# A change to a kernel

A Trainium2 kernel in raw Bass. Each change is traced through the code before it is run; then its result is given, and at the end why.

## The inputs

From the reference program:

~~~python
kernel_name = 'mk_gnn_resnorm_d4_gnn_r32_dc1c43'
~~~

The reference program's inputs, by name, type and shape:

~~~text
x: float32 [3125, 32]
src: int32 [53125]
dst: int32 [53125]
edge_attr_2: float32 [53125, 2]
L0_gnn_W_gat: float32 [32, 128]
L0_gnn_attn_l: float32 [4, 32]
L0_gnn_attn_r: float32 [4, 32]
L0_gnn_W_ih: float32 [96, 128]
L0_gnn_W_hh: float32 [96, 32]
L0_gnn_b_ih: float32 [96]
L0_gnn_b_hh: float32 [96]
L1_gnn_lambda_max: float32 [1]
L1_gnn_cheb_W: float32 [96, 32]
L1_gnn_cheb_b: float32 [32]
L1_gnn_src_W: float32 [32, 32]
L1_gnn_src_b: float32 [32]
L1_gnn_dst_W: float32 [32, 32]
L1_gnn_dst_b: float32 [32]
L1_gnn_attn: float32 [1, 32]
L2_gnn_weight: float32 [4, 4, 32, 32]
L3_gnn_beta: float32 [1]
~~~

## The kernel

This version passes the check below. Parts that the changes do not touch are left out, as marked.

~~~python
from contextlib import ExitStack
import concourse.bass as bass
from concourse import mybir
F32 = mybir.dt.float32
I32 = mybir.dt.int32
BF16 = mybir.dt.bfloat16
F16 = mybir.dt.float16
ALU = mybir.AluOpType
ACT = mybir.ActivationFunctionType
X_AXIS = mybir.AxisListType.X
BIG = 1.0e30
TINY = 1.0e-30
SKIP = 1.0e6
LN_EPS = 1.0e-5
NORM_EPS = 1.0e-12
class Count:
    def __init__(self, n=0):
        self.n = n
        self.reg = None
        self.per = 0
    def up(self, k=1):
        self.n += k
        return self.at()
    def at(self, ahead=0):
        if self.reg is None:
            return self.n + ahead
        return self.reg * self.per + (self.n + ahead)
    def enter(self, reg, per):
        self.reg, self.per, self.first = reg, per, self.n
    def leave(self, turns):
        assert self.n - self.first == self.per, (self.n - self.first, self.per)
        self.n = self.first + self.per * turns
        self.reg = None
def gnn_kernel(nc, x, src, dst, edge_attr, W_gat, attn_l, attn_r, W_ih, W_hh, b_ih, b_hh,
               lambda_max, cheb_W, cheb_b, src_W, src_b, dst_W, dst_b, attn, weight, beta, out):
    N, D = x.shape
    E = src.shape[0]
    H = attn_l.shape[0]
    P = 128
    NP = 125
    J = N // NP
    T = E // NP
    L = 25
    CH = T // L
    TURNS = (CH - 5) // 2
    HG = D + 1
# ... lines 47 to 49 left out
    KV, KU = weight.shape[1], weight.shape[0]
    K2 = KU * KV
    CELLS = KU - 1
    CORNERS = 4
    YROW = CELLS * CELLS * CORNERS * D
    assert K2 * D == 512 and KU == KV == 4 and L == J and H * D == P
    assert N == NP * J and E == NP * T and T == CH * L and CH == 2 * TURNS + 5
    WIDTH = 2.0 / (KU - 1)
    assert KU == 4
    GT = 4
    GROUPS = [range(g, min(g + GT, J)) for g in range(0, J, GT)]
    MID = N // 2
    assert MID <= 2048
    BANK = 512
    LS = 5
    SLOTS = L // LS
    BLOCKS = J // LS
    ACT_HOT = [(c, t) for c in range(SLOTS) for t in range(LS) if t == 4]
    PE_COLS = {"gat": 7, "cheb0": 10, "cheb1": 10, "gatv2": 8, "agnn": 9}
    PE_MOST = max(PE_COLS.values())
    PG = 4
    SLOT = 16
    with ExitStack() as ctx:
        def sb(name, shape, dt=F32):
            return ctx.enter_context(nc.sbuf_tensor(name, shape, dt))
        def sem(name):
            return ctx.enter_context(nc.semaphore(name))
        def dram(name, shape, dt=F32):
            return nc.dram_tensor(name, shape, dt, kind="Internal").ap()
        tab0_dram = dram("tab0_dram", (N, W0))
        tab_cheb_dram = [dram("tab_cheb0_dram", (N, D)), dram("tab_cheb1_dram", (N, D))]
# ... lines 81 to 117 left out
        scan = sb("scan", [P, 2, L * C0])
        edges_d = sb("edges_d", [P, T * D])
# ... lines 120 to 124 left out
        prod = sb("prod", [NP, L, D])
# ... lines 126 to 132 left out
        X = sb("X", [NP, J, D])
        agg = sb("agg", [P, J, C0])
        aggn = sb("aggn", [NP, J, P])
        bigT = sb("bigT", [P, J * NP])
# ... lines 137 to 139 left out
        work = sb("work", [NP, J, D])
        work2 = sb("work2", [NP, J, D])
# ... lines 142 to 145 left out
        srcc = sb("srcc", [NP, SLOTS, LS])
        srcc_neg = sb("srcc_neg", [NP, SLOTS, LS])
        nodes16 = sb("nodes16", [NP, N], F16)
# ... lines 149 to 167 left out
        ps = ctx.enter_context(nc.psum_tensor("ps", [P, 8, 512], F32))
# ... lines 169 to 178 left out
        group_copied = sem("group_copied")
# ... lines 180 to 185 left out
        products_stored = [sem("products_stored0"), sem("products_stored1")]
# ... lines 187 to 215 left out
        sources_ready = sem("sources_ready")
        parts_ready = sem("parts_ready")
        onehot_ready = sem("onehot_ready")
        act_onehot_ready = sem("act_onehot_ready")
        half_hot_ready = sem("half_hot_ready")
        onehot_used = sem("onehot_used")
# ... lines 222 to 225 left out
        def nodes(a):
            return a.rearrange("(p j) c -> p (j c)", j=J)
# ... lines 228 to 243 left out
        PASSES = {
# ... lines 245 to 250 left out
        ORDER = list(PASSES)
        GATHERED = {name: HG if name == "agnn" else D + H if name == "gat" else D for name in PASSES}
        STACKS = {D: stacks[0:3 * D, 0:D], HG: stacks[0:3 * HG, D:D + HG],
                  D + H: stacks[0:3 * (D + H), D + HG:2 * D + HG + H]}
        def table_parts(name):
            w = GATHERED[name]
            return nodes16[:, :].bitcast(BF16)[:, 0:J * 3 * w].rearrange("p (j c) -> p j c", j=J)
        def flat2(t):
            return t[0:NP, :, :].rearrange("p a b -> p (a b)")
        def source_hots(name):
            if name == "gat":
                lots = [flat2(agg), flat2(aggn), bigT[0:NP, :], edges_d[0:NP, T * H + 3 * H * HG * L:],
                        flat2(work), flat2(work2)]
            elif name in ("cheb0", "cheb1"):
                lots = [edges_d[0:NP, :], flat2(agg)]
            else:
                lots = [flat2(agg), flat2(aggn), smallT[0:NP, :], scan[0:NP, 0, L * C1:], scan[0:NP, 1, L * C1:],
                        flat2(work), flat2(work2)]
            n = PE_COLS[name] * NP
            cut = [a.bitcast(BF16)[:, i * n:(i + 1) * n] for a in lots for i in range(2 * a.shape[1] // n)]
            return cut[0:J]
        def banks(name, b):
            n = PE_COLS[name]
            return [(3 * b + i, a, min(PG, n - a)) for i, a in enumerate(range(0, n, PG))]
        def scan_views(name):
            C = max(PASSES[name][4], 0) * HG or D
            free = edges_d[0:NP, T * H:] if name == "gat" else bigT[0:NP, :]
            z = [free[:, b * C * L:(b + 1) * C * L].rearrange("p (c t) -> p c t", t=L) for b in range(2)]
            return z, free[:, 2 * C * L:3 * C * L].rearrange("p (c t) -> p c t", t=L), C
        staged = edges_d[0:NP, 0:2 * LS * YROW].rearrange("p (b j c) -> p b j c", b=2, j=LS)
        slots = edges_d[:, 0:SLOTS * LS * CORNERS * D].rearrange("p (s c) -> p s c", s=SLOTS)
        at = 2 * LS * YROW
        basis = edges_d[0:NP, at:at + T * CORNERS].rearrange("p (t k) -> p t k", k=CORNERS)
        tents = bigT[0:NP, 0:4 * T].rearrange("p (d a t) -> p d a t", d=2, a=2)
        free = aggn[:, :, :].rearrange("p j c -> p (j c)")
        coord, cell, offset = (free[:, i * 2 * T:(i + 1) * 2 * T].rearrange("p (d t) -> p d t", d=2) for i in range(3))
        cell_i = free[:, 6 * T:7 * T].bitcast(I32)
        parts = agg[0:NP, :, :].rearrange("p j c -> p (j c)").bitcast(BF16)[:, 0:SLOTS * LS * 3 * D]\
            .rearrange("p (s t c) -> p s t c", s=SLOTS, t=LS)
        hots = [t.bitcast(BF16)[0:NP, i * N:(i + 1) * N]
                for t, i in [(scan[:, :, :].rearrange("p b c -> p (b c)"), 0),
                             (scan[:, :, :].rearrange("p b c -> p (b c)"), 1),
                             (scan[:, :, :].rearrange("p b c -> p (b c)"), 2),
                             (scan[:, :, :].rearrange("p b c -> p (b c)"), 3),
                             (bigT[:, :], 0), (bigT[:, :], 1)]]
        half_hot = hots[LS]
        with nc.Block() as block:
            @block.sync
            def _(sp):
                vec_sync, scanned = Count(), Count()
                gathered = [Count(), Count()]
                sp.dma_start(dst_i[:, :], dst_grid).then_inc(graph_loaded, SLOT)
                sp.dma_start(src_f[:, :].bitcast(I32), src_grid).then_inc(weights_loaded, SLOT)
                sp.dma_start(X[:, :, :].rearrange("p j c -> p (j c)"), nodes(x)).then_inc(x_loaded, SLOT)
                for t, a in [
                    (w_gat[:, :], W_gat),
                    (att_lr[:, 0, :], attn_l.rearrange("h f -> (h f)").partition_broadcast(D)),
                    (att_lr[:, 1, :], attn_r.rearrange("h f -> (h f)").partition_broadcast(D)),
# ... lines 309 to 334 left out
                def store_table(a, t):
                    sp.wait_ge(vec_for_sync, vec_sync.up())
                    sp.dma_start(nodes(a), t).then_inc(table_stored, SLOT)
                def load_edges(a, width, lots):
                    sp.wait_ge(scattered, lots * SLOT)
                    sp.dma_start(edges_d[:, 0:T * width], a.rearrange("(p t) c -> p (t c)", t=T))\
                        .then_inc(edges_in, SLOT)
# ... lines 342 to 345 left out
                    def load_sources(k, b, t0):
                        if hots_n.n and k == 0:
                            sp.wait_ge(source_hots_ready, hots_n.at())
                        if k >= 2:
                            sp.wait_ge(source_hots_ready, hots_n.at(-BLOCKS))
                        hots_n.up(BLOCKS)
                        n = PE_COLS[name]
                        sp.dma_start(src16[0:NP, b, 0:n * NP], srcT_dram[bass.ds(t0 + L - n, n), :]
                                     .rearrange("t p -> (t p)").partition_broadcast(NP)).then_inc(src16_in[b], SLOT)
                    def step(k, b, t0):
                        if gathered[b].n or k >= 2:
                            sp.wait_ge(rows_in[b], gathered[b].at())
                        sp.dma_start(idx[0:NP, b, :], src_grid[:, bass.ds(t0, L)]).then_inc(idx_in[b], SLOT)
                        gathered[b].up(SLOT * (L - PE_COLS[name]))
                        if k < CH - 1:
                            load_sources(k + 1, 1 - b, t0 + L)
                        if k >= 2:
                            store(b, t0 - 2 * L)
                    def store(b, t0):
                        sp.wait_ge(rows_turned, scanned.up())
                        sp.dma_start(grid[:, bass.ds(t0 * C, L * C)], scan[:, b, 0:L * C])\
                            .then_inc(scan_stored[b], SLOT)
# ... lines 368 to 375 left out
                TP = T // 5
# ... lines 377 to 389 left out
                for g in range(J // LS):
                    sp.wait_ge(group_copied, copied + (g + 1) * LS)
                    sp.dma_start(tab_y_dram.rearrange("(p j r) c -> p j (r c)", j=J, r=CELLS * CELLS)
                                 [:, g * LS:(g + 1) * LS, :], staged[:, g % 2, :, :])\
                        .then_inc(products_stored[g % 2], SLOT)
                    if g == 0:
                        sp.wait_ge(cells_made, 1)
                        sp.dma_start(cell_grid, cell_i).then_inc(cells_stored, SLOT)
                sp.wait_ge(cells_stored, SLOT)
                def load_indices(turn0, first):
                    for c in range(SLOTS):
                        if not first:
                            sp.wait_ge(slot_in[c], slot_n[c].up(SLOT * LS))
                        sp.dma_start(idx[0:NP, 0, c * LS:(c + 1) * LS], cell_grid[:, bass.ds(turn0 + c * LS, LS)])\
                            .then_inc(slot_idx_in[c], SLOT)
# ... lines 405 to 447 left out
                def gather(o, table, index, s):
                    pool.indirect_dma_start(o, None, table, bass.IndirectOffsetOnAxis(index, 0)).then_inc(s, SLOT)
                def scatter(table, index, rows_, last):
                    pool.indirect_dma_start(table, bass.IndirectOffsetOnAxis(index, 0), rows_, None,
                                            bounds_check=last, oob_is_err=False).then_inc(scattered, SLOT)
                    put.up(SLOT)
                def scatter_starts(a, c):
                    for j in range(J):
                        scatter(a, start_i[:, j:j + 1], scat[:, j, 0:c], E - 1)
# ... lines 457 to 459 left out
                    def step(k, b, t0):
                        pool.wait_ge(idx_in[b], loaded[b].up(SLOT))
                        if k >= 2:
                            pool.wait_ge(rows_used, used.up())
                        if fences.n:
                            pool.wait_ge(fence_done, fences.at())
                        pool.tensor_tensor(fence[:, b:b + 1], ones[:, 0:1], ones[:, 1:2], ALU.add)\
                            .then_inc(fence_done, 1)
                        fences.up()
                        for t in range(L - PE_COLS[name]):
                            gather(rows[:, b, t * width:(t + 1) * width], table, idx[:, b, t:t + 1], rows_in[b])
# ... lines 471 to 504 left out
                def gather_slot(c):
                    for t in range(LS):
                        gather(slots[:, c, t * CORNERS * D:(t + 1) * CORNERS * D], tab_y_dram,
                               idx[:, 0, c * LS + t:c * LS + t + 1], slot_in[c])
# ... lines 509 to 534 left out
            def _(pe):
                operand, group, copied = Count(), Count(), Count()
                def in_groups(product, groups=GROUPS):
                    for tiles in groups:
                        n = group.n
                        if n >= 2:
                            pe.wait_ge(group_copied, n - 1)
                        for a, j in enumerate(tiles):
                            ins = product(ps[:, n % 2, :], a, j)
                        ins.then_inc(group_in_psum, 1)
                        group.up()
                def all_copied():
                    pe.wait_ge(group_copied, group.n)
                def tile_T(t, j):
                    return t[:, j * NP:(j + 1) * NP]
# ... lines 550 to 598 left out
                def sum_into_sources():
                    hot, act_hot, part = Count(), Count(), Count()
                    def turn_of(begin, end):
                        for c in range(SLOTS):
                            pe.wait_ge(parts_ready, part.up())
                            for t in range(LS):
                                if (c, t) in ACT_HOT:
                                    pe.wait_ge(act_onehot_ready, act_hot.up())
                                else:
                                    pe.wait_ge(onehot_ready, hot.up())
                                for at in range(0, N, BANK):
                                    n = min(BANK, N - at)
                                    ins = pe.matmul(ps[0:3 * D, at // BANK, 0:n], parts[:, c, t, :],
                                                    hots[t][:, at:at + n], start=(begin and c == 0 and t == 0),
                                                    stop=(end and c == SLOTS - 1 and t == LS - 1))
                                ins.then_inc(onehot_used, 1)
                    turn_of(True, False)
                    with pe.Fori(0, CH - 2) as turn:
                        part.enter(turn, SLOTS)
                        act_hot.enter(turn, len(ACT_HOT))
                        hot.enter(turn, L - len(ACT_HOT))
                        turn_of(False, False)
                    for n in (part, act_hot, hot):
                        n.leave(CH - 2)
                    turn_of(False, True)
                pe.wait_ge(consts_made, 14)
# ... lines 625 to 629 left out
                TP = T // 5
# ... lines 631 to 658 left out
                def gates(bank, a, j):
                    pe.matmul(bank[0:NP, a * P:(a + 1) * P], tile_T(bigT, j), w_agg[:, :], start=True, stop=False)
                    return pe.matmul(bank[0:NP, a * P:(a + 1) * P], tile_T(smallT, j)[0:D + 1, :], w_x[:, :],
                                     start=False, stop=True)
# ... lines 663 to 690 left out
            def _(act):
                group, arg, value = Count(), Count(), Count()
                def copy_groups(place, source, func=ACT.Copy, groups=GROUPS):
                    for tiles in groups:
                        bank = ps[:, group.n % 2, :]
                        act.wait_ge(group_in_psum, group.up())
                        nc.scalar.activation(place(tiles), source(bank, len(tiles)), func)\
                            .then_inc(group_copied, 1)
                def apply(func, t):
                    act.wait_ge(vec_for_act, arg.up())
                    nc.scalar.activation(t, t, func).then_inc(act_for_vec, 1)
                    value.up()
                def columns(tiles):
                    return slice(tiles[0] * NP, (tiles[-1] + 1) * NP)
# ... lines 705 to 707 left out
                def copy_gathered(k, b, name):
                    width, w, n = PASSES[name][1], GATHERED[name], PE_COLS[name]
                    if filled.n or k >= 1:
                        act.wait_ge(rows_gathered, filled.at())
                    act.wait_ge(source_hots_used, hots_n.up(BLOCKS))
                    for bank, a, cols in banks(name, b):
                        ins = nc.scalar.activation(three[0:3 * w, a * NP:(a + cols) * NP],
# ... lines 715 to 718 left out
                    if k >= 2:
                        act.wait_ge(rows_used, filled.at(-1))
                    act.wait_ge(rows_gathered, filled.up())
                    nc.scalar.activation(
                        rows[0:NP, b, (L - n) * width:L * width].rearrange("p (t c) -> p t c", c=width)[:, :, 0:w],
# ... lines 724 to 726 left out
                def copy_next(k, b, name):
                    if k < CH - 1:
                        copy_gathered(k + 1, 1 - b, name)
                def turn_rows(k, b, C, z):
                    act.wait_ge(chunk_scanned, scanned.up())
                    if stored[b].n or k >= 2:
                        act.wait_ge(scan_stored[b], stored[b].at())
                    stored[b].up(SLOT)
                    rows_ = scan[0:NP, b, 0:L * C].rearrange("p (t c) -> p t c", c=C)
                    n = z.shape[1]
                    return rows_[:, :, 0:n], z.rearrange("p c t -> p t c"), rows_[:, :, n:C]
                def softmax_pass(name):
                    table, width, scan_dram, C, heads = PASSES[name]
                    z, keep, n = scan_views(name)
                    def step(k, b, t0):
                        gathered[b].up(SLOT * (L - PE_COLS[name]))
                        apply(ACT.Exp, rw[:, b, :, 0:heads, :])
                        act.wait_ge(act_for_vec, value.at())
                        nc.scalar.activation(
                            keep.rearrange("p (h g) t -> p h g t", g=HG)[:, :, :, 1:L],
# ... lines 747 to 758 left out
                def sum_pass(name):
                    z, keep, n = scan_views(name)
                    def step(k, b, t0):
                        act.wait_ge(rows_in[b], gathered[b].up(SLOT * (L - PE_COLS[name])))
                        act.wait_ge(rows_filled, filled.at())
                        nc.scalar.activation(z[b], rows[0:NP, b, 0:L * D].rearrange("p (t c) -> p c t", c=D),
                                             ACT.Copy).then_inc(rows_used, 1)
                        act.wait_ge(vec_for_act, arg.up())
                        nc.scalar.activation(keep[:, :, 1:L],
                                             samec[:, b, 1:L].unsqueeze(1).broadcast_to([NP, D, L - 1]),
# ... lines 769 to 777 left out
                def layer_norm():
                    apply(ACT.Sqrt, nodew[:, 7, :])
# ... lines 780 to 783 left out
                copy_groups(lambda tiles: aggn[:, tiles[0]:tiles[-1] + 1, :].rearrange("p j c -> p (j c)"),
                            lambda bank, n: bank[0:NP, 0:n * P])
                act.wait_ge(group_copied, group.n)
                nc.scalar.activation(aggn[:, :, 0:2 * D], aggn[:, :, 0:2 * D], ACT.Sigmoid).then_inc(act_for_vec, 1)
                value.up()
# ... lines 789 to 800 left out
                for j in range(J):
                    g = j // LS
                    if g >= 2 and j % LS == 0:
                        act.wait_ge(products_stored[g % 2], SLOT * (g // 2))
                    made_ = ps[0:NP, group.n % 2, :].rearrange("p (u v c) -> p u v c", u=KU, v=KV)
                    to = staged[:, g % 2, j % LS, :].rearrange("p (v u a c) -> p v u a c", v=CELLS, u=CELLS, a=2)
                    act.wait_ge(group_in_psum, group.up())
                    for v in range(CELLS):
                        for a in range(2):
                            ins = nc.scalar.activation(
                                to[:, v, :, a, :].rearrange("p u (b c) -> p u b c", b=2),
                                made_[:, a:a + CELLS, v:v + 2, :], ACT.Copy)
                    ins.then_inc(group_copied, 1)
                sources, half, hot_used = Count(), Count(), Count(-L)
                def one_hots(first):
                    act.wait_ge(sources_ready, sources.up())
                    if first:
                        act.wait_ge(nodes16_made, 1)
                    for c in range(SLOTS):
                        for t in range(LS):
                            hot_used.up()
                            if (c, t) not in ACT_HOT:
                                continue
                            if half.n:
                                act.wait_ge(act_onehot_ready, half.at())
                            nc.scalar.activation(half_hot, nodes16[:, :], ACT.Square,
                                                 bias=srcc_neg[:, c, t:t + 1]).then_inc(half_hot_ready, 1)
                            half.up()
                            act.wait_ge(half_hot_ready, half.at())
                            if not first or c:
                                act.wait_ge(onehot_used, hot_used.at(L - LS))
                            nc.scalar.activation(hots[t], half_hot, ACT.Relu, bias=1.0, scale=-1.0)\
                                .then_inc(act_onehot_ready, 1)
                one_hots(True)
                with act.Fori(0, CH - 1) as turn:
                    for c, per in ((sources, 1), (half, len(ACT_HOT)), (hot_used, L)):
                        c.enter(turn, per)
                    one_hots(False)
                copy_groups(lambda tiles: work2[:, tiles[0]:tiles[-1] + 1, :],
                            lambda bank, n: bank[0:NP, 0:n * D].rearrange("p (j c) -> p j c", j=n))
                layer_norm()
                apply(ACT.Sqrt, nodew[:, 7, :])
                softmax_pass("agnn")
                apply(ACT.Exp, nodew[:, 0:2, :])
                layer_norm()
            @block.vector
            def _(vec):
# ... lines 848 to 852 left out
                CUM, PREV, DEG, SOME, DINV, DSOME, MEAN, RSTD, RN, ROW, CNT, TMP, SELF = range(13)
                def per_node(slot):
                    return nodew[:, slot, :]
                def over(a, n):
                    return a.unsqueeze(len(a.shape)).broadcast_to(list(a.shape) + [n])
# ... lines 858 to 860 left out
                def start_hots(k, b, name):
                    making.update(row=0 if k < CH else J, b=b, hots=source_hots(name), n=PE_COLS[name] * NP)
                    if k < CH:
                        vec.wait_ge(src16_in[b], src16_n[b].up(SLOT))
                def more_hots(count=1):
                    for j in range(making["row"], min(making["row"] + count, J)):
                        if j % LS == 0 and not making.get("first"):
                            vec.wait_ge(source_hots_used, hots_n.at(1 - BLOCKS))
                        ins = vec.tensor_scalar(making["hots"][j], src16[0:NP, making["b"], 0:making["n"]],
                                                node_c[:, j:j + 1], None, ALU.is_equal)
                        if j % LS == LS - 1:
                            ins.then_inc(source_hots_ready, 1)
                            hots_n.up()
                        making["row"] = j + 1
                def settle():
                    more_hots()
                    vec.wait_ge(vec_done, own.up())
                vec.memset(scan[:, :, :], 0.0).then_inc(scan_cleared, 1)
                vec.memset(mended[:, :], 0.0)
                vec.memset(scat[:, :, :], 0.0)
# ... lines 881 to 949 left out
                TP = T // 5
# ... lines 951 to 1000 left out
                def fill_edges(width, at, filled=vec_done):
                    ed = edges_d[0:NP, 0:T * width].rearrange("p (t c) -> p t c", c=width)
                    vec.wait_ge(edges_in, edges_n.up(SLOT))
                    vec.wait_ge(first_in, first_n.up(SLOT))
                    vec.tensor_copy(ed[:, 0, :], first_row[0:NP, at:at + width]).then_inc(vec_done, 1)
                    settle()
                    for c in range(width):
                        ins = vec.tensor_tensor_scan(ed[:, :, c], same[:, :], ed[:, :, c], 0.0, ALU.mult, ALU.add)
                    ins.then_inc(filled, 1)
                    if filled is vec_done:
                        settle()
# ... lines 1012 to 1029 left out
                HOT_COUNTS = [(hots_n, 2 * BLOCKS), (filled, 2), (src16_n[0], SLOT), (src16_n[1], SLOT)]
                def start_scans(name):
                    z, keep, n = scan_views(name)
                    vec.memset(z[1][:, :, L - 1:L], 0.0)
                    vec.memset(keep[:, :, 0:1], 0.0)
                    vec.memset(mrun[:, 1, :, L:L + 1], -BIG).then_inc(vec_done, 1)
                    settle()
                def scan_chunk(z, keep, b):
                    flat = z[b].rearrange("p c t -> p (c t)")
                    vec.tensor_tensor_scan(flat, keep.rearrange("p c t -> p (c t)"), flat, 0.0,
                                           ALU.mult, ALU.add).then_inc(chunk_scanned, 1)
                    scanned.up()
# ... lines 1042 to 1126 left out
                def finish_sums():
                    vec.wait_ge(pe_for_vec, pe_n.up())
                    vec.wait_ge(local_in, local_n.up(SLOT))
                    vec.tensor_tensor(mended[0:NP, 0:D], local[0:NP, 0:D], ps[0:NP, 6, 0:D], ALU.add)\
                        .then_inc(vec_for_pool, 1)
                    vec.wait_ge(agg_in, agg_n.up(J * SLOT))
# ... lines 1133 to 1153 left out
                def divide(heads):
                    a = agg[0:NP, :, 0:heads * HG].rearrange("p j (h g) -> p j h g", g=HG)
                    rd = rden[:, :, 0:heads]
                    vec.tensor_scalar(rd, a[:, :, :, D], TINY, None, ALU.max).then_inc(vec_done, 1)
                    settle()
                    vec.reciprocal(rd, rd).then_inc(vec_done, 1)
                    settle()
                    vec.tensor_tensor(rd, rd, over(per_node(SOME), heads), ALU.mult).then_inc(vec_done, 1)
                    settle()
                    return a[:, :, :, 0:D], over(rd, D)
# ... lines 1164 to 1190 left out
                def gat_logits(r, t0):
                    ed = edges_d[0:NP, bass.ds(t0 * H, L * H)].rearrange("p (t h) -> p h t", h=H)
                    vec.tensor_tensor(logit[:, :, :], r[:, :, D:D + H].rearrange("p t h -> p h t"), ed, ALU.add)\
                        .then_inc(vec_done, 1)
                    settle()
                    vec.scalar_tensor_tensor(logit[:, :, :], logit[:, :, :], 0.2, logit[:, :, :], ALU.mult, ALU.max)\
                        .then_inc(vec_done, 1)
                    settle()
# ... lines 1199 to 1209 left out
                vec.wait_ge(act_for_vec, act_n.up())
                vec.tensor_tensor(work2[:, :, :], X[:, :, :], work[:, :, :], ALU.subtract).then_inc(vec_done, 1)
                settle()
                vec.tensor_tensor(work2[:, :, :], work2[:, :, :], aggn[:, :, D:2 * D], ALU.mult).then_inc(vec_done, 1)
                settle()
                vec.tensor_tensor(work[:, :, :], work[:, :, :], work2[:, :, :], ALU.add).then_inc(vec_done, 1)
                settle()
                vec.tensor_scalar(work2[:, :, :], work[:, :, :], 0.0, None, ALU.min).then_inc(vec_for_act, 1)
                vec.wait_ge(act_for_vec, act_n.up())
                vec.scalar_tensor_tensor(work[:, :, :], work[:, :, :], 0.0, work2[:, :, :], ALU.max, ALU.add)\
# ... lines 1220 to 1229 left out
                vec.tensor_tensor(work[:, :, :], agg[0:NP, :, 0:D], over(per_node(DSOME), D), ALU.mult)
                vec.tensor_scalar(work2[:, :, :], X[:, :, :], scal[:, 4:5], None, ALU.mult).then_inc(vec_done, 1)
                settle()
                vec.scalar_tensor_tensor(aggn[:, :, D:2 * D], work[:, :, :], scal[:, 3:4], work2[:, :, :],
# ... lines 1234 to 1244 left out
                vec.scalar_tensor_tensor(aggn[:, :, 2 * D:3 * D], work[:, :, :], scal[:, 5:6], work2[:, :, :],
                                         ALU.mult, ALU.add).then_inc(vec_for_pe, 1)
                vec.wait_ge(group_copied, group_n.up(3 * len(GROUPS)))
                vec.tensor_copy(tabD, aggn[:, :, 0:D]).then_inc(vec_for_sync, 1)
                vec.tensor_copy(scat[0:NP, :, :], aggn[:, :, D:2 * D]).then_inc(vec_for_sync, 1)
                begin_pass("gatv2", tabD, 5)
                fill_edges(D, 0)
                def gatv2_logits(r, t0):
                    ed = edges_d[0:NP, bass.ds(t0 * D, L * D)].rearrange("p (t c) -> p t c", c=D)
                    vec.tensor_tensor(prod[:, :, :], r, ed, ALU.add).then_inc(vec_done, 1)
                    settle()
                    vec.scalar_tensor_tensor(prod[:, :, :], prod[:, :, :], 0.2, prod[:, :, :], ALU.mult, ALU.max)\
                        .then_inc(vec_done, 1)
                    settle()
                    vec.tensor_tensor(prod[:, :, :], prod[:, :, :], att1[:, :].unsqueeze(1).broadcast_to([NP, L, D]),
                                      ALU.mult).then_inc(vec_done, 1)
                    settle()
                    vec.tensor_reduce(logit[:, 0, :], prod[:, :, :], X_AXIS, ALU.add).then_inc(vec_done, 1)
                    settle()
                softmax_pass("gatv2", gatv2_logits)
                num, rd = divide(1)
                vec.tensor_tensor(work[:, :, :], num[:, :, 0, :], rd[:, :, 0, :], ALU.mult).then_inc(vec_done, 1)
                settle()
                vec.tensor_tensor(X[:, :, :], X[:, :, :], work[:, :, :], ALU.add).then_inc(vec_done, 1)
                settle()
                layer_norm(vec_for_pe)
# ... lines 1271 to 1290 left out
                vec.tensor_scalar(tents, tents, -1.0, 1.0, ALU.mult, ALU.add).then_inc(vec_done, 1)
                settle()
                vec.tensor_scalar(tents, tents, 0.0, None, ALU.max).then_inc(vec_done, 1)
                settle()
                for a in range(2):
                    for b in range(2):
                        ins = vec.tensor_tensor(basis[:, :, 2 * a + b], tents[:, 0, a, :], tents[:, 1, b, :], ALU.mult)
                ins.then_inc(vec_done, 1)
                settle()
                for b in range(2):
                    vec.wait_ge(scan_stored[b], len(ORDER[:-1]) * SLOT * ((CH + 1 - b) // 2))
                slot_n = [Count() for c in range(SLOTS)]
                hot_used = Count(-LS)
                def spline_turn(t0, first):
                    if not first:
                        vec.wait_ge(onehot_ready, made.at())
                        vec.wait_ge(act_onehot_ready, act_made.at())
                    now = src_f[:, bass.ds(t0, L)]
                    vec.tensor_scalar(srcc[:, :, :].rearrange("p s t -> p (s t)"), now, 1.0, None, ALU.mult)
                    vec.tensor_scalar(srcc_neg[:, :, :].rearrange("p s t -> p (s t)"), now, -1.0, None, ALU.mult)\
                        .then_inc(sources_ready, 1)
                    for c in range(SLOTS):
                        slot = slots[0:NP, c, :].rearrange("p (t k f) -> p t k f", k=CORNERS, f=D)
                        msg = prod[:, c * LS:(c + 1) * LS, :]
                        vec.wait_ge(slot_in[c], slot_n[c].up(SLOT * LS))
                        vec.tensor_tensor(slot, slot, over(basis[:, bass.ds(t0 + c * LS, LS), :], D), ALU.mult)\
                            .then_inc(vec_done, 1)
                        settle()
                        vec.tensor_reduce(msg, slot.rearrange("p t k f -> p t f k"), X_AXIS, ALU.add)\
                            .then_inc(slot_used, 1)
                        slots_n.up()
                        vec.wait_ge(slot_used, slots_n.at())
                        high, mid, low = (parts[:, c, :, i * D:(i + 1) * D] for i in range(3))
                        vec.tensor_copy(high, msg).then_inc(vec_done, 1)
                        settle()
                        vec.tensor_tensor(msg, msg, high, ALU.subtract).then_inc(vec_done, 1)
                        settle()
                        vec.tensor_copy(mid, msg).then_inc(vec_done, 1)
                        settle()
                        vec.tensor_tensor(msg, msg, mid, ALU.subtract).then_inc(vec_done, 1)
                        settle()
                        vec.tensor_copy(low, msg).then_inc(parts_ready, 1)
                        for t in range(LS):
                            hot_used.up()
                            if (c, t) in ACT_HOT:
                                act_made.up()
                                continue
                            made.up()
                            if not first or c:
                                vec.wait_ge(onehot_used, hot_used.at())
                            vec.tensor_scalar(hots[t], nodes16[:, :], srcc[:, c, t:t + 1], None, ALU.is_equal)\
                                .then_inc(onehot_ready, 1)
                slots_n, made, act_made = Count(), Count(), Count()
                before = own.n
                vec.wait_ge(nodes16_made, 1)
                spline_turn(0, True)
                with vec.Fori(0, CH - 1) as turn:
                    per_turn = [(slots_n, SLOTS), (made, L - len(ACT_HOT)), (act_made, len(ACT_HOT)), (hot_used, L), (own, own.n - before)] + \
                        [(c, SLOT * LS) for c in slot_n]
                    for c, per in per_turn:
                        c.enter(turn, per)
                    spline_turn(turn * L + L, False)
                for c, per in per_turn:
                    c.leave(CH - 1)
                vec.wait_ge(onehot_used, T)
                vec.tensor_copy(bigT[0:3 * D, :], ps[0:3 * D, 0:7, :].rearrange("p n c -> p (n c)")[:, 0:N])\
                    .then_inc(vec_for_pe, 1)
                vec.wait_ge(group_copied, group_n.up(2 * len(GROUPS) + J))
                vec.tensor_tensor(X[:, :, :], X[:, :, :], work2[:, :, :], ALU.add).then_inc(vec_done, 1)
                settle()
                layer_norm()
                vec.tensor_tensor(work[:, :, :], X[:, :, :], X[:, :, :], ALU.mult).then_inc(vec_done, 1)
                settle()
                vec.tensor_reduce(per_node(RSTD), work[:, :, :], X_AXIS, ALU.add).then_inc(vec_for_act, 1)
                vec.wait_ge(act_for_vec, act_n.up())
                vec.tensor_scalar(per_node(RN), per_node(RSTD), NORM_EPS, None, ALU.max).then_inc(vec_done, 1)
# ... lines 1367 to 1373 left out
                vec.wait_ge(vec_for_sync, 7)
                vec.tensor_tensor(work[:, :, :], scat[0:NP, :, :], scat[0:NP, :, :], ALU.mult).then_inc(vec_done, 1)
                settle()
                vec.tensor_reduce(per_node(TMP), work[:, :, :], X_AXIS, ALU.add).then_inc(vec_done, 1)
                settle()
                vec.tensor_scalar(per_node(SELF), per_node(TMP), scal[:, 1:2], None, ALU.mult)
                begin_pass("agnn", tabG, 7)
                fill_edges(D, 0)
                def agnn_logits(r, t0):
                    ed = edges_d[0:NP, bass.ds(t0 * D, L * D)].rearrange("p (t c) -> p t c", c=D)
                    vec.tensor_tensor(prod[:, :, :], r[:, :, 0:D], ed, ALU.mult).then_inc(vec_done, 1)
                    settle()
                    vec.tensor_reduce(logit[:, 0, :], prod[:, :, :], X_AXIS, ALU.add).then_inc(vec_done, 1)
                    settle()
                    vec.scalar_tensor_tensor(logit[:, 0, :], logit[:, 0, :], scal[:, 1:2], r[:, :, D],
                                             ALU.mult, ALU.mult).then_inc(vec_done, 1)
                    settle()
# ... lines 1391 to 1402 left out
                vec.tensor_tensor(work2[:, :, :], X[:, :, :], over(nodew[:, 1, :], D), ALU.mult)
                vec.tensor_tensor(per_node(TMP), agg[0:NP, :, D], nodew[:, 0, :], ALU.mult).then_inc(vec_done, 1)
                settle()
                vec.tensor_tensor(work[:, :, :], work[:, :, :], work2[:, :, :], ALU.add)
# ... lines 1407 to 1411 left out
                settle()
                vec.tensor_tensor(work[:, :, :], work[:, :, :], over(per_node(TMP), D), ALU.mult).then_inc(vec_done, 1)
                settle()
                vec.scalar_tensor_tensor(work[:, :, :], work[:, :, :], 0.0, X[:, :, :], ALU.max, ALU.add)\
                    .then_inc(vec_done, 1)
                settle()
                vec.tensor_tensor(X[:, :, :], X[:, :, :], work[:, :, :], ALU.add).then_inc(vec_done, 1)
                settle()
                layer_norm(vec_for_sync)
_INS = ["x", "src", "dst", "edge_attr_2", "L0_gnn_W_gat", "L0_gnn_attn_l", "L0_gnn_attn_r", "L0_gnn_W_ih",
# ... lines 1422 to 1424 left out
def kernel(**inputs):
# ... lines 1426 to 1431 left out
    for name in _INS:
        a = np.ascontiguousarray(inputs[name])
        arrays[f"in_{name}"] = a
        args.append(nc.dram_tensor(f"in_{name}", a.shape, mb.dt.from_np(a.dtype), kind="ExternalInput").ap())
    shape = inputs["x"].shape
    out = nc.dram_tensor("out", shape, mb.dt.float32, kind="ExternalOutput").ap()
# ... lines 1438 to 1441 left out
~~~

## The check

Each version is built for the chip and then run in the instruction-level simulator with its race detector on. The run must end, and the outputs must be finite and agree with the reference within bounds. A version can fail by a data race, a semaphore race, a deadlock, NaN or inf, wrong values, a read of memory that it has not written, or a refusal by the build. The simulator fills memory that was never written with NaN and refuses most reads of bytes that still belong to an earlier tile.

## Change 1, to the kernel above

~~~diff
--- before.py
+++ after.py
@@ -65,7 +65,7 @@
     SLOTS = L // LS
     BLOCKS = J // LS
     ACT_HOT = [(c, t) for c in range(SLOTS) for t in range(LS) if t == 4]
-    PE_COLS = {"gat": 7, "cheb0": 10, "cheb1": 10, "gatv2": 8, "agnn": 9}
+    PE_COLS = {"gat": 8, "cheb0": 10, "cheb1": 10, "gatv2": 9, "agnn": 10}
     PE_MOST = max(PE_COLS.values())
     PG = 4
     SLOT = 16
@@ -260,9 +260,9 @@
         def source_hots(name):
             if name == "gat":
                 lots = [flat2(agg), flat2(aggn), bigT[0:NP, :], edges_d[0:NP, T * H + 3 * H * HG * L:],
-                        flat2(work), flat2(work2)]
+                        flat2(work), flat2(work2), flat2(prod)]
             elif name in ("cheb0", "cheb1"):
-                lots = [edges_d[0:NP, :], flat2(agg)]
+                lots = [edges_d[0:NP, :], flat2(agg), flat2(work), flat2(work2)]
             else:
                 lots = [flat2(agg), flat2(aggn), smallT[0:NP, :], scan[0:NP, 0, L * C1:], scan[0:NP, 1, L * C1:],
                         flat2(work), flat2(work2)]
@@ -287,13 +287,15 @@
         cell_i = free[:, 6 * T:7 * T].bitcast(I32)
         parts = agg[0:NP, :, :].rearrange("p j c -> p (j c)").bitcast(BF16)[:, 0:SLOTS * LS * 3 * D]\
             .rearrange("p (s t c) -> p s t c", s=SLOTS, t=LS)
-        hots = [t.bitcast(BF16)[0:NP, i * N:(i + 1) * N]
-                for t, i in [(scan[:, :, :].rearrange("p b c -> p (b c)"), 0),
-                             (scan[:, :, :].rearrange("p b c -> p (b c)"), 1),
-                             (scan[:, :, :].rearrange("p b c -> p (b c)"), 2),
-                             (scan[:, :, :].rearrange("p b c -> p (b c)"), 3),
-                             (bigT[:, :], 0), (bigT[:, :], 1)]]
-        half_hot = hots[LS]
+        NA = N + N % 2
+        def lay(t, at, count):
+            return [t.bitcast(BF16)[0:NP, at + i * NA:at + i * NA + N] for i in range(count)]
+        hots = [lay(scan[:, :, :].rearrange("p b c -> p (b c)"), 0, 4) + lay(bigT[:, :], 0, 1),
+                lay(edges_d[:, :], 2 * SLOTS * LS * CORNERS * D, LS)]
+        half_hot = lay(agg[:, :, :].rearrange("p j c -> p (j c)"), SLOTS * LS * 3 * D, 1)[0]
+        assert 2 * SLOTS * LS * CORNERS * D + LS * NA <= 2 * at
+        HOT_LAG = [1, 3] + [2] * (SLOTS - 2)
+        assert SLOTS % 2 == 1
         with nc.Block() as block:
             @block.sync
             def _(sp):
@@ -609,7 +611,7 @@
                                 for at in range(0, N, BANK):
                                     n = min(BANK, N - at)
                                     ins = pe.matmul(ps[0:3 * D, at // BANK, 0:n], parts[:, c, t, :],
-                                                    hots[t][:, at:at + n], start=(begin and c == 0 and t == 0),
+                                                    hots[c % 2][t][:, at:at + n], start=(begin and c == 0 and t == 0),
                                                     stop=(end and c == SLOTS - 1 and t == LS - 1))
                                 ins.then_inc(onehot_used, 1)
                     turn_of(True, False)
@@ -816,6 +818,8 @@
                     act.wait_ge(sources_ready, sources.up())
                     if first:
                         act.wait_ge(nodes16_made, 1)
+                        for b in range(2):
+                            act.wait_ge(products_stored[b], SLOT * ((J // LS + 1 - b) // 2))
                     for c in range(SLOTS):
                         for t in range(LS):
                             hot_used.up()
@@ -827,9 +831,9 @@
                                                  bias=srcc_neg[:, c, t:t + 1]).then_inc(half_hot_ready, 1)
                             half.up()
                             act.wait_ge(half_hot_ready, half.at())
-                            if not first or c:
-                                act.wait_ge(onehot_used, hot_used.at(L - LS))
-                            nc.scalar.activation(hots[t], half_hot, ACT.Relu, bias=1.0, scale=-1.0)\
+                            if not first or c >= HOT_LAG[c]:
+                                act.wait_ge(onehot_used, hot_used.at(L - HOT_LAG[c] * LS))
+                            nc.scalar.activation(hots[c % 2][t], half_hot, ACT.Relu, bias=1.0, scale=-1.0)\
                                 .then_inc(act_onehot_ready, 1)
                 one_hots(True)
                 with act.Fori(0, CH - 1) as turn:
@@ -1300,7 +1304,7 @@
                 for b in range(2):
                     vec.wait_ge(scan_stored[b], len(ORDER[:-1]) * SLOT * ((CH + 1 - b) // 2))
                 slot_n = [Count() for c in range(SLOTS)]
-                hot_used = Count(-LS)
+                hot_used = Count()
                 def spline_turn(t0, first):
                     if not first:
                         vec.wait_ge(onehot_ready, made.at())
@@ -1312,40 +1316,47 @@
                     for c in range(SLOTS):
                         slot = slots[0:NP, c, :].rearrange("p (t k f) -> p t k f", k=CORNERS, f=D)
                         msg = prod[:, c * LS:(c + 1) * LS, :]
+                        high, mid, low = (parts[:, c, :, i * D:(i + 1) * D] for i in range(3))
+                        def one_hot(t):
+                            hot_used.up()
+                            if (c, t) in ACT_HOT:
+                                act_made.up()
+                                return
+                            made.up()
+                            if not first or c >= HOT_LAG[c]:
+                                vec.wait_ge(onehot_used, hot_used.at(-HOT_LAG[c] * LS))
+                            vec.tensor_scalar(hots[c % 2][t], nodes16[:, :], srcc[:, c, t:t + 1], None, ALU.is_equal)\
+                                .then_inc(onehot_ready, 1)
                         vec.wait_ge(slot_in[c], slot_n[c].up(SLOT * LS))
                         vec.tensor_tensor(slot, slot, over(basis[:, bass.ds(t0 + c * LS, LS), :], D), ALU.mult)\
                             .then_inc(vec_done, 1)
+                        if c == 0:
+                            vec.wait_ge(sources_ready, sources_n.up())
+                        one_hot(0)
                         settle()
                         vec.tensor_reduce(msg, slot.rearrange("p t k f -> p t f k"), X_AXIS, ALU.add)\
                             .then_inc(slot_used, 1)
                         slots_n.up()
+                        one_hot(1)
                         vec.wait_ge(slot_used, slots_n.at())
-                        high, mid, low = (parts[:, c, :, i * D:(i + 1) * D] for i in range(3))
                         vec.tensor_copy(high, msg).then_inc(vec_done, 1)
+                        one_hot(2)
                         settle()
                         vec.tensor_tensor(msg, msg, high, ALU.subtract).then_inc(vec_done, 1)
+                        one_hot(3)
                         settle()
                         vec.tensor_copy(mid, msg).then_inc(vec_done, 1)
                         settle()
                         vec.tensor_tensor(msg, msg, mid, ALU.subtract).then_inc(vec_done, 1)
                         settle()
                         vec.tensor_copy(low, msg).then_inc(parts_ready, 1)
-                        for t in range(LS):
-                            hot_used.up()
-                            if (c, t) in ACT_HOT:
-                                act_made.up()
-                                continue
-                            made.up()
-                            if not first or c:
-                                vec.wait_ge(onehot_used, hot_used.at())
-                            vec.tensor_scalar(hots[t], nodes16[:, :], srcc[:, c, t:t + 1], None, ALU.is_equal)\
-                                .then_inc(onehot_ready, 1)
-                slots_n, made, act_made = Count(), Count(), Count()
+                        one_hot(4)
+                slots_n, made, act_made, sources_n = Count(), Count(), Count(), Count()
                 before = own.n
                 vec.wait_ge(nodes16_made, 1)
                 spline_turn(0, True)
                 with vec.Fori(0, CH - 1) as turn:
-                    per_turn = [(slots_n, SLOTS), (made, L - len(ACT_HOT)), (act_made, len(ACT_HOT)), (hot_used, L), (own, own.n - before)] + \
+                    per_turn = [(slots_n, SLOTS), (sources_n, 1), (made, L - len(ACT_HOT)), (act_made, len(ACT_HOT)), (hot_used, L), (own, own.n - before)] + \
                         [(c, SLOT * LS) for c in slot_n]
                     for c, per in per_turn:
                         c.enter(turn, per)
~~~

### Trace

1. The hunks, in the diff's order.
 - `PE_COLS`: gat 7 to 8, gatv2 8 to 9, agnn 9 to 10. This touches `source_hots`, `banks`, gather counts and `src16` widths.
 - `source_hots`: gat gains `flat2(prod)`; the cheb passes gain `work` and `work2`.
 - `hots` becomes two sets: `scan` plus `bigT`, and `edges_d`. `half_hot` moves to `agg`. `HOT_LAG = [1, 3, 2, 2, 2]` is new.
 - PE reads `hots[c % 2][t]`.
 - ACT adds waits on `products_stored` and takes its lag from `HOT_LAG`.
 - VectorE starts `hot_used` at 0, spreads the one-hots between the part splits, and waits on `sources_ready` through `sources_n`.

2. Shapes. `K2 * D == 512` with K2 = 16 gives D = 32, H = 4, HG = 33. L = J = 25 gives N = 3125, SLOTS = BLOCKS = 5 and YROW = 9·4·32 = 1152. `at` = 11520. `basis` needs 11520 + 4T ≤ 32T and CH is odd, so T ≥ 425. The values of C0 and C1 are in left-out lines. C0 must hold at least 4·33 = 132, and `turn_rows` has columns `n:C` beyond those. One extra column per head would give 136 and 34.

3. Does `cut[0:J]` still hold 25 entries? For gat, n = 1000. `agg` gives 6, `aggn` (6400) gives 6, and `bigT` (6250) gives 6. At T = 425, `edges_d` from 1700 + 9900 = 11600 leaves 2000 fp32, which is 4000 bf16, giving 4. `work`, `work2` and `prod` at 1600 each give 3. The total is 25, so `prod` is needed and sufficient.

4. For gatv2, n = 1125, with C0 = 136 and C1 = 34: `agg` (6800) 6, `aggn` 5, `smallT` 5 if it has J·NP columns as `tile_T` implies, each scan tail (5100) 4, then `work`. That is 25. For agnn, n = 1250: 5 + 5 + 5 + 4 + 4 + 1 + 1 = 25. With C0 = 132 and C1 = 33 the scan tails would be 4950, giving 3 each and a total of 23. That would be an index error in `making["hots"][j]`. The extra columns in `turn_rows` speak for 136 and 34. The definitions are not shown, so this stays a residual risk, not a finding. For cheb, n = 1250: `edges_d` gives 21 and `agg` 5, so the first 25 are unchanged and the added lots are unused.

5. Are the newly used source areas live? In gat, `gat_logits` works in `logit`; `prod` appears in printed code only in gatv2, agnn and the spline. `work` and `work2` are rewritten after the pass. For gatv2, `work` was last consumed before `begin_pass("gatv2", ...)`, and the pass result goes to `work` afterwards. For agnn, `work2` was last read by `X + work2` before the layer norm, and is next written after the pass. The preparations before gat and the middle of `softmax_pass` are partly left out, so no conflict is shown there.

6. Banks: 8 columns use 2 banks, and 9 or 10 use 3 (4, 4, 1 or 2). `3 * b + i` stays in 0..5, and 4·125 = 500 ≤ 512 columns. `PE_MOST` stays 10. The printed gather counts all use `L - PE_COLS[name]`, so SP, Pool and ACT agree.

7. Extents of the new hots. NA = 3126. `scan` needs 4·3126 = 12504 bf16, and even C0 = 132 gives 13200. `bigT` needs 3125 of 6250. The second set starts at bf16 2·3200 = 6400 and ends by 6400 + 15630 = 22030, below `basis` at 23040; the gathered slots end at 6400. `half_hot` spans 2400 to 5525 in `agg`; `parts` ends at exactly 2400. All bases are even, so bf16 alignment holds.

8. The second set overlaps `staged`. Can a one-hot overwrite products that SP is still storing? Five groups mean products_stored[0] ends at 48 and [1] at 32. ACT's formula gives (6//2)·16 = 48 and (5//2)·16 = 32. VectorE has no such wait, but its first write there is at c = 1, after `slot_in[0]` and `slot_in[1]` reached 80. Those gathers read `tab_y_dram`, which needs both stores complete. Pool's wait is in left-out lines, but the gather's own data requires it; the order carries over.

9. `half_hot` in `agg`: its last readers on VectorE are the `divide(1)` operations and the multiply that takes their results, followed by `settle()`. ACT writes after `sources_ready`, which comes later on VectorE. The tents in `bigT` were consumed into `basis` and settled before the same point. Square waits for the previous Relu through `act_onehot_ready`, so the single buffer is safe.

10. Buffer reuse, by turn. Chunks 0..4 use sets 0, 1, 0, 1, 0. Next turn, c = 0 reuses set 0 from the previous c = 4, lag 1; c = 1 reuses set 1 from the previous c = 3, lag 3; c = 2, 3, 4 have lag 2. In the first turn `c >= HOT_LAG[c]` skips 0 and 1 and waits from 2, where (2, 0) asks 11 − 10 = 1, the matmul of (0, 0). First loop trip, c = 0, t = 0: 26 − 5 = 21, hot (4, 0) of turn 0. At c = 1, t = 0: 31 − 15 = 16, hot (3, 0). All match the last user of the buffer.

11. ACT starts at −25 and adds 25 − 5·lag, so c = 1, t = 4 in its first loop trip waits for 10 + 25 − 15 = 20, hot (3, 4). That matches too. In a middle trip, `reg * 25` is added on both sides of the handshake. The last trip is served by PE's `turn_of(False, True)`, and VectorE waits for T overall.

12. Is `srcc` written before the earlier one-hot reads it? The wait `sources_ready` sits before `one_hot(0)` at c = 0. The increment is on `srcc_neg`, directly after `srcc` on the strict FIFO VectorE, so completion of the second covers the first. This wait is needed, since the Trainium skill's Vector page says DRAIN does not make a same-engine read-after-write safe. `sources_n` is 1 in the first turn, then reg + 2, and it is listed in `per_turn`. Overwriting `srcc` next turn waits for all `made` and `act_made` hots.

13. The `vec_done` count: five increments and five `settle()` calls per chunk remain. The one-hots increment only `onehot_ready`. Calls 0..3 give 4 per chunk, 20 per turn, equal to L − 5; call 4 only counts ACT's. The `leave` assertions hold.

14. Are `parts` overwritten too early? `high` for c is written after `one_hot(1)`, which waited for PE at chunk c − 3 or later, while the old `parts[:, c]` was used five chunks back. Deadlock? A hot in chunk c waits on chunk c − lag, whose parts and hots were issued earlier; PE waits for parts of c, which follow the hots. No cycle forms.

15. Afterwards `bigT` is overwritten only after `onehot_used` ≥ T. The agnn edge load waits on `scattered`; its scatters take `scat` computed after the spline, so PE's reads of the `edges_d` hots are over.

16. Weighing: no printed line yields a fault. The riskiest new access is the second hot set over `staged` and across turns; ACT's `products_stored` waits, VectorE's `slot_in` waits and `HOT_LAG` close it. What remains is the exact 25-entry count for agnn and unseen uses of `work`, `work2` and `prod` around gat. The forecast is a pass.

Verdict before the run: it passes the check (chance of passing: 81 in 100).

### Result

The version passed the check.

## Why change 1 passed

A near version failed with a data race:

~~~text
RaceCondition: Single-core race (core 0)
WRITE(edges_d) without proper synchronization with prior op READ(edges_d) that updates products_stored1 to 32, but this WRITE only waited on products_stored1 >= 16. The prior op is SDMA packets on HWDGE queue of SP (qSPDynamicHW) engines 0,1,2,3,4 (#243 on engine 0).
Prior Instruction I-493 :  SP DMACopy wait:S[group_copied]>=69 out=[dt.float32@tab_y_dram_set+17280:[[28800, 125], [1, 5760]]] in=[dt.float32@edges_d_set+5760:[[13600, 125], [1, 5760]]] queue=qSPDynamicHW mode=Copy oob_is_err=True cce_op=AluOpType.bypass single_packet=False ant_dge_precooked=True  update:S[products_stored1]+=16
[cut]
~~~

From that version to this one:

~~~diff
--- before.py
+++ after.py
@@ -819,4 +819,6 @@
                     if first:
                         act.wait_ge(nodes16_made, 1)
+                        for b in range(2):
+                            act.wait_ge(products_stored[b], SLOT * ((J // LS + 1 - b) // 2))
                     for c in range(SLOTS):
                         for t in range(LS):
@@ -1329,4 +1331,6 @@
                         vec.tensor_tensor(slot, slot, over(basis[:, bass.ds(t0 + c * LS, LS), :], D), ALU.mult)\
                             .then_inc(vec_done, 1)
+                        if c == 0:
+                            vec.wait_ge(sources_ready, sources_n.up())
                         one_hot(0)
                         settle()
@@ -1348,10 +1352,10 @@
                         vec.tensor_copy(low, msg).then_inc(parts_ready, 1)
                         one_hot(4)
-                slots_n, made, act_made = Count(), Count(), Count()
+                slots_n, made, act_made, sources_n = Count(), Count(), Count(), Count()
                 before = own.n
                 vec.wait_ge(nodes16_made, 1)
                 spline_turn(0, True)
                 with vec.Fori(0, CH - 1) as turn:
-                    per_turn = [(slots_n, SLOTS), (made, L - len(ACT_HOT)), (act_made, len(ACT_HOT)), (hot_used, L), (own, own.n - before)] + \
+                    per_turn = [(slots_n, SLOTS), (sources_n, 1), (made, L - len(ACT_HOT)), (act_made, len(ACT_HOT)), (hot_used, L), (own, own.n - before)] + \
                         [(c, SLOT * LS) for c in slot_n]
                     for c, per in per_turn:
~~~

The most easily broken place is the second one-hot set, `lay(edges_d[:, :], 2 * SLOTS * LS * CORNERS * D, LS)`, which lies over `staged`. `hots[1][4]` covers fp32 columns 9452 to 11015 of `edges_d`; the second half of `staged` covers 5760 to 11520.

The message names the read: SP's I-493 stores from `edges_d_set+5760` and brings `products_stored1` to 32, so it is group g = 3. The write is likely ACT's Relu into `hots[c % 2][t]` at (1, 4). ACT's staging loop waits at g = 3 for `SLOT * (g // 2)` = 16, exactly the ">= 16" in the message, and nothing later on ACT covers I-493. `sources_ready` is raised before VectorE waits on `slot_in`, so it does not imply the store is over.

This version adds `act.wait_ge(products_stored[b], SLOT * ((J // LS + 1 - b) // 2))`, that is 48 and 32, before ACT's first one-hot. The other lines of the repair make VectorE wait on its own `sources_ready` before it reads `srcc`; they order nothing against the stores. VectorE first writes set 1 at c = 1, after `slot_in[0]` and `slot_in[1]` show that gathers from `tab_y_dram` landed.

The deciding rule, from the message and, for the full count, the Trainium skill's DMA page: a compute engine may overwrite the source of an SP store behind a wait that covers that DMA's full completion count, its own or, like VectorE's on `slot_in`, one reached through another engine's wait; ACT's wait for `products_stored1` >= 16 did not cover I-493. Before the change, ACT's hot lay in `bigT`, outside `staged`.

On a chip. No chip run of this version is shown, and a pass in the simulator leaves that open.

The trace in hindsight. The forecast was right, and step 8 decided it: it asked about `staged`, recounted 48 and 32, and found ACT's new waits. Step 10's lags 1, 3, 2, 2, 2 also recount correctly.

Step 7 is off by one: "`scan` needs 4·3126 = 12504 bf16". The fourth hot ends at 3·3126 + 3125 = 12503; the fit is unaffected.

The message's row of 13600 confirms T = 425. The pass settles step 4's doubt about 25 entries for agnn, since a shortage would fail in `making["hots"][j]`. It also clears, for the simulator, step 5's doubt about `work`, `work2` and `prod`. Steps 4, 5, 8, 9 and 15 rested partly on left-out lines: the widths C0 and C1, the neighbouring passes, Pool's wait, the spline set-up and Pool's scatter order.

To carry over. When a buffer is moved onto a region that DMAs still read as staging, check each engine that writes it for a wait reaching the last store's full count; a wait left from recycling the staging halves stops one store short.
